# A change to a kernel

A Trainium2 kernel in Tile for eight cores. Each change is traced through the code before it is run; then its result is given, and at the end why.

## The kernel

This version passes the check below. Lines that stand in the diff are not repeated here, as marked.

~~~python
import contextlib
from collections import deque
import numpy as np
import concourse.bass as bass
from concourse import mybir
from concourse.kernels.custom_comms.operand import get_peer_info
from concourse.libnrt import ArmIdentity
F32 = mybir.dt.float32
BF16 = mybir.dt.bfloat16
I32 = mybir.dt.int32
AF = mybir.ActivationFunctionType
ALU = mybir.AluOpType
# ... lines 13 to 18 stand in the diff
T = 4
NE = 4
NH = 16
HD = 32
BN_EPS = 1e-5
LN_EPS = 1e-5
GROUPS = [list(range(8))]
def input_shard_spec():
    return {
        "x": (("core_a", "core_b", "hbm"), None, None),
        "adj": (("core_a", "core_b", "hbm"), None, None),
    }
def kernel(tc, ins, outs):
    nc = tc.nc
    x, adj, out = ins["x"], ins["adj"], outs[0]
    pid = nc.sync.partition_id()
    ident_np = np.eye(128, dtype=np.float32)
    sel_np = np.zeros((128, 16), np.float32)
    for p in range(16):
        sel_np[p, p % 8] = 1.0
    sel_np[0:8, 8] = 1.0
    sel_np[8:16, 9] = 1.0
    sel_np[:, 10:14] = np.arange(4)[None, :]
    ident_d = nc.inline_tensor(ident_np, "ident_f32")
    sel_d = nc.inline_tensor(sel_np, "sel_f32")
    pa_of = {}
    for k in range(128):
        a = ArmIdentity(k, n=128)
        pa_of[a.logical] = a.pa
    with contextlib.ExitStack() as st:
        cp = st.enter_context(tc.sbuf_pool(name="const", bufs=1))
        wp = st.enter_context(tc.sbuf_pool(name="work", bufs=1))
        pp = st.enter_context(tc.sbuf_pool(name="probs", bufs=2))
        sp = st.enter_context(tc.sbuf_pool(name="small", bufs=2))
        ps = st.enter_context(tc.psum_pool(name="ps", bufs=5))
        po = st.enter_context(tc.psum_pool(name="po", bufs=2))
        pf = st.enter_context(tc.psum_pool(name="pf", bufs=1))
        def bank(dt=F32):
            return ps.tile([128, 512 if dt == F32 else 1024], dt, name="s", tag="s")
        def olbank():
# ... lines 59 to 64 stand in the diff
        identf = cp.tile([128, 128], F32, name="identf")
        self32 = cp.tile([128, 16], F32, name="self32")
        rwb = cp.tile([128, T, NE], BF16, name="rwb")
# ... lines 68 to 82 stand in the diff
        nc.vector.memset(ones32[:], 1.0)
        eps = cp.tile([128, 1], F32, name="eps")
        nc.vector.memset(eps[:], LN_EPS)
        identb = cp.tile([128, 128], BF16, name="identb")
        nc.vector.tensor_copy(identb[:], identf[:])
        rwf = cp.tile([128, T, NE], F32, name="rwf")
        nc.vector.tensor_copy(rwf[:], rwb[:])
        def rsqrt_eps(dst, src):
            nc.scalar.activation(dst, src, AF.Ln, bias=eps[:])
            nc.scalar.activation(dst, dst, AF.Exp, scale=-0.5)
        xT = [wp.tile([128, T, N], BF16, name=f"xT{b}", tag=f"X{b}") for b in range(NB)]
        aT = [wp.tile([128, T, N], BF16, name=f"aT{b}", tag=f"D{b}") for b in range(NB)]
        eT = [wp.tile([128, T, N], BF16, name=f"eT{b}") for b in range(NB)]
        oT = [wp.tile([128, T, N], F32, name=f"oT{b}", tag=f"Z{b}") for b in range(NB)]
        tT = [wp.tile([128, T, N], BF16, name=f"tT{b}", tag=f"F{b}") for b in range(NB)]
        wsel = [wp.tile([128, T, D], BF16, name=f"wsel{b}", tag=f"C{b}") for b in range(NB)]
        ST = cp.tile([128, NB, T, 2], F32, name="ST")
        xs = cp.tile([128, NB, T], F32, name="xs")
        sc = cp.tile([128, NB, NE], F32, name="sc")
# ... lines 102 to 120 stand in the diff
                nc.tensor.matmul(
                    spm[:, 0:NE], lhsT=xs[:, b, h : h + 1].to_broadcast([128, 128]), rhs=rwf[:, h, :],
                    start=h == 0, stop=h == T - 1,
                )
            nc.vector.scalar_tensor_tensor(sc[:, b, :], spm[:, 0:NE], 1.0 / N, rbb[:], op0=ALU.mult, op1=ALU.add)
            mx = sp.tile([128, 1], F32, name="mx")
            nc.vector.tensor_reduce(mx[:], sc[:, b, :], axis=AX.X, op=ALU.max)
            pen = sp.tile([128, NE], F32, name="pen")
            nc.vector.tensor_scalar(pen[:], sc[:, b, :], mx[:], 4.0, op0=ALU.is_lt, op1=ALU.mult)
            nc.vector.tensor_tensor(pen[:], pen[:], iota, op=ALU.add)
            mi = sp.tile([128, 1], F32, name="mi")
            nc.vector.tensor_reduce(mi[:], pen[:], axis=AX.X, op=ALU.min)
            nc.vector.tensor_scalar_min(mi[:], mi[:], 3.0)
            nc.vector.tensor_copy(idx[:, b : b + 1], mi[:])
            nc.vector.tensor_scalar(oh[:, b, :], iota, mi[:], None, op0=ALU.is_equal)
            ev = nc.sync.value_load(idx[0:1, b : b + 1], min_val=0, max_val=NE - 1)
            nc.sync.dma_start(
                out=wsel[b][:],
                in_=ins["L0_gnn_expert_w"][bass.ds(ev, 1), :, :].rearrange("e (t p) k -> p (e t) k", p=128),
            )
        def agg(b):
            for h in range(T):
                tps = bank()
                for m in range(T):
                    nc.tensor.matmul(
                        tps[:], lhsT=xn[b][:, m, h * 128 : (h + 1) * 128], rhs=aT[b][:, m, :],
# ... lines 147 to 153 stand in the diff
                    nc.tensor.matmul(
                        ops[:], lhsT=wsel[b][:, h, k * 128 : (k + 1) * 128], rhs=tT[b][:, h, :],
                        start=h == 0, stop=h == T - 1,
                    )
                nc.scalar.activation(oT[b][:, k, :], ops[:], AF.Copy)
# ... lines 159 to 174 stand in the diff
        oha = cp.tile([16, 8, NE], F32, name="oha")
        with tc.collective(replica_groups=GROUPS, shared_outs=[oha[:]], sems=1) as cc:
# ... lines 177 to 185 stand in the diff
        sps = fbank()
        nc.tensor.transpose(sps[0:16, 0:128], ST[:].rearrange("p b t s -> p (b t s)"), identf[:])
        stm = cp.tile([16, 128], F32, name="stm")
        nc.vector.tensor_copy(stm[:], sps[0:16, 0:128])
        sta = cp.tile([16, 8, 128], F32, name="sta")
        with tc.collective(replica_groups=GROUPS, shared_outs=[sta[:]], sems=1) as cc:
# ... lines 192 to 223 stand in the diff
        for a in range(2):
            for b in range(NB):
                gtmp = sp.tile([128, T, NE], F32, name="gtmp")
                nc.vector.tensor_tensor(
                    gtmp[:],
                    gbT[:, a].rearrange("p e t -> p t e"),
                    oh[:, b, :].unsqueeze(1).to_broadcast([128, T, NE]),
                    op=ALU.mult,
                )
# ... lines 233 to 274 stand in the diff
        oTn = [wp.tile([128, T, N], BF16, name=f"oTn{b}", tag=["RWq", "RWk"][b]) for b in range(NB)]
        zT = [wp.tile([128, T, N], BF16, name=f"zT{b}", tag=f"F{b}") for b in range(NB)]
        zs = [wp.tile([128, T, N], BF16, name=f"zs{b}", tag=f"C{b}") for b in range(NB)]
        qT = [wp.tile([128, T, N], BF16, name=f"qT{b}", tag=f"A{b}") for b in range(NB)]
        kT = [wp.tile([128, T, N], BF16, name=f"kT{b}", tag=f"B{b}") for b in range(NB)]
        V = [wp.tile([128, T, D], BF16, name=f"V{b}", tag=f"D{b}") for b in range(NB)]
# ... lines 281 to 318 stand in the diff
            for k in range(T):
                nc.vector.tensor_tensor(zs[b][:, k, :], zT[b][:, k, :], rbc[b][:], op=ALU.mult)
        def qk_mm(b, d, w, f):
            for h in range(T):
                nc.tensor.matmul(
                    f[:], lhsT=wT[w][:, h, d * 128 : (d + 1) * 128], rhs=zT[b][:, h, :], start=h == 0, stop=h == T - 1
                )
        def qk_post(b, d, w, f):
            dst = qT if w == "Wq" else kT
            nc.vector.tensor_tensor(dst[b][:, d, :], f[:], rbc[b][:], op=ALU.mult)
        def v_mm(b, t, f):
            for h in range(T):
                nc.tensor.matmul(
                    f[:], lhsT=zT[b][:, h, t * 128 : (t + 1) * 128], rhs=wT["Wv"][:, h, :], start=h == 0, stop=h == T - 1
                )
        def v_post(b, t, f):
            nc.vector.tensor_scalar(V[b][:, t, :], f[:], rstd[b][:, t : t + 1], None, op0=ALU.mult)
        def wo_mm(b, t, f, ds=range(T), first=True, last=True):
            for d in ds:
                nc.tensor.matmul(
                    f[:], lhsT=oTn[b][:, d, t * 128 : (t + 1) * 128], rhs=wT["Wo"][:, d, :],
                    start=first and d == ds[0], stop=False if not last else d == ds[-1],
                )
        def res_mm(b, t, f):
            for k in range(T):
                nc.tensor.matmul(
# ... lines 345 to 359 stand in the diff
            recv = cc.sems[2 * b + half]
            g = G[b][half]
            t0 = 2 * half
            for arm in tc.SwitchCoreId([POOL], n=128):
                r = arm.logical % 8
                base = arm.logical - r
                root = pa_of[base]
                if r == 0:
                    total = 0
                    for s in range(1, 8):
                        total += get_peer_info(pa_of[base + s], root).peer_dma_mask.bit_count()
                    cc.wait_entry_barrier(synchronizes=[g[:]])
                    cc.wait_inc(recv, total, acquire=[g[:]])
                else:
                    info = get_peer_info(arm.pa, root)
                    cc.remote_dma(
                        g[:, r - 1].rearrange("p t c -> p (t c)"),
                        ob[b][:, t0 : t0 + 2, :].rearrange("p t c -> p (t c)"),
                        remote_sem=recv, pid=info.peer_pid, routing_id=info.peer_routing_id,
                        dma_engine_mask=info.peer_dma_mask,
                    )
            nc.sync.dma_start(out=outv[b, :, 0, t0 : t0 + 2], in_=ob[b][:, t0 : t0 + 2, :], cond=pid == 0)
# ... lines 382 to 399 stand in the diff
        def v_units(b):
            for t in range(T):
                unit(lambda f, t=t: v_mm(b, t, f), lambda f, t=t: v_post(b, t, f))
        def wo_units(b, half, cc):
            for t in (2 * half, 2 * half + 1):
# ... lines 405 to 415 stand in the diff
            b, half, q, mp = groups[g]
            n0 = half * 256
            tiles = [bank() for _ in range(4)]
            for mi in range(2):
                m = 2 * mp + mi
                for j in range(4):
                    nc.tensor.matmul(
                        tiles[j][:, mi * 256 : mi * 256 + 256],
                        lhsT=kT[b][32 * j : 32 * j + 32, q, m * 128 : (m + 1) * 128],
# ... lines 425 to 432 stand in the diff
                )
                if j % 2:
                    nc.vector.tensor_tensor(
                        p2[:, j - 1 : j + 1], p[:, j - 1 : j + 1],
# ... lines 437 to 442 stand in the diff
            if mp == 0:
                ols[g] = olbank()
            ol = ols[g - mp]
            p2 = p2s.pop(g)
            for mi in range(2):
                m = 2 * mp + mi
                for j in range(4):
                    h = 4 * q + j
                    nc.tensor.matmul(
                        ol[32 * j : 32 * j + 32, 0:256], lhsT=V[b][:, m, h * 32 : h * 32 + 32], rhs=p2[:, j, mi, :],
                        start=m == 0, stop=False,
                    )
                for j in range(4):
                    nc.tensor.matmul(
# ... lines 457 to 463 stand in the diff
                nc.vector.tensor_tensor(
                    oTn[b][:, q, half * 256 : half * 256 + 256], ol[:, 0:256], lr[:], op=ALU.mult
                )
        with tc.collective(
# ... lines 468 to 536 stand in the diff
~~~

## The check

Each version is built for the chip and then run in the instruction-level simulator with its race detector on. The run must end, and the outputs must be finite and agree with the reference within bounds. A version can fail by a data race, a semaphore race, a deadlock, NaN or inf, wrong values, a read of memory that it has not written, or a refusal by the build. The simulator fills memory that was never written with NaN and refuses most reads of bytes that still belong to an earlier tile. Tile gives a tile its slot at its first write; tiles of one tag take their slots in the order in which the code first writes them, while other ready work may be reordered; a deadlock over slots is found when the kernel is built.

## Change 1, to the kernel above

~~~diff
--- before.py
+++ after.py
@@ -13,6 +13,9 @@
 AX = mybir.AxisListType
 PE = mybir.EngineType.PE
 POOL = mybir.EngineType.Pool
+ACT = mybir.EngineType.Activation
+DVE = mybir.EngineType.DVE
+SP = mybir.EngineType.SP
 NB = 2
 N = 512
 D = 512
@@ -59,6 +62,7 @@
             return po.tile([128, 512], F32, name="ol", tag="ol")
         def fbank():
             return pf.tile([128, 512], F32, name="f", tag="f")
+        st.enter_context(tc.manual_schedule(engines={PE, ACT, DVE, SP}))
         nc.scalar.preload_act_table_set("natural_log_exp_and_others")
         xn = [wp.tile([128, T, D], BF16, name=f"xn{b}", tag=f"A{b}") for b in range(NB)]
         an = [wp.tile([128, T, N], BF16, name=f"an{b}", tag=f"B{b}") for b in range(NB)]
@@ -68,15 +72,30 @@
         rbb = cp.tile([128, NE], BF16, name="rbb")
         gb = cp.tile([32, 128], BF16, name="gb")
         wraw = {}
-        nc.gpsimd.dma_start(out=identf[:], in_=ident_d[:, :])
+        nc.scalar.dma_start(out=identf[:], in_=ident_d[:, :])
         for b in range(NB):
-            nc.sync.dma_start(out=xn[b][:], in_=x[b].rearrange("(t p) d -> p t d", p=128))
-            nc.scalar.dma_start(out=an[b][:], in_=adj[b].rearrange("(t p) m -> p t m", p=128))
-        nc.gpsimd.dma_start(out=rwb[:], in_=ins["L0_gnn_router_w"][:, :].rearrange("(t p) e -> p t e", p=128))
-        nc.gpsimd.dma_start(out=rbb[:], in_=ins["L0_gnn_router_b"][:].partition_broadcast(128))
+            xv = x[b].rearrange("(t p) d -> p t d", p=128)
+            av_ = adj[b].rearrange("(t p) m -> p t m", p=128)
+            if b == 0:
+                for i in range(2):
+                    nc.sync.dma_start(out=xn[b][:, 2 * i : 2 * i + 2, :], in_=xv[:, 2 * i : 2 * i + 2, :])
+                for i in range(2):
+                    nc.sync.dma_start(out=an[b][:, 2 * i : 2 * i + 2, :], in_=av_[:, 2 * i : 2 * i + 2, :])
+            else:
+                nc.sync.dma_start(out=xn[b][:], in_=xv)
+                nc.sync.dma_start(out=an[b][:], in_=av_)
+        nc.scalar.dma_start(out=rwb[:], in_=ins["L0_gnn_router_w"][:, :].rearrange("(t p) e -> p t e", p=128))
+        nc.scalar.dma_start(out=rbb[:], in_=ins["L0_gnn_router_b"][:].partition_broadcast(128))
         nc.gpsimd.dma_start(out=self32[:], in_=sel_d[:, :])
         nc.gpsimd.dma_start(out=gb[0:16, :], in_=ins["L0_gnn_bn_gamma"][:, :].rearrange("e (t k) -> (e t) k", k=128))
         nc.gpsimd.dma_start(out=gb[16:32, :], in_=ins["L0_gnn_bn_beta"][:, :].rearrange("e (t k) -> (e t) k", k=128))
+        warm = cp.tile([128, 512], BF16, name="warm")
+        nc.vector.memset(warm[:], 0.0)
+        def warm_pe(n):
+            w = olbank()
+            for _ in range(n):
+                nc.tensor.matmul(w[:], lhsT=warm[:, 0:128], rhs=warm[:], start=True, stop=True)
+        warm_pe(9)
         ones_f = cp.tile([128, 128], F32, name="ones_f")
         nc.vector.memset(ones_f[:], 1.0)
         ones32 = cp.tile([128, 32], BF16, name="ones32")
@@ -102,19 +121,22 @@
         oh = cp.tile([128, NB, NE], F32, name="oh")
         idx = cp.tile([128, NB], I32, name="idx")
         iota = self32[:, 10:14]
+        def transpose4(src, outs_, t_outer):
+            order = [(t, h) for t in range(T) for h in range(T)] if t_outer else [(t, h) for h in range(T) for t in range(T)]
+            for t, h in order:
+                nc.tensor.transpose(
+                    outs_[h][:, t * 128 : (t + 1) * 128], src[:, t, h * 128 : (h + 1) * 128], identb[:]
+                )
         def x_transpose(b):
+            tps = [bank(BF16) for _ in range(T)]
+            transpose4(xn[b], tps, b == 0)
             for h in range(T):
-                tp = bank(BF16)
-                for t in range(T):
-                    nc.tensor.transpose(tp[:, t * 128 : (t + 1) * 128], xn[b][:, t, h * 128 : (h + 1) * 128], identb[:])
-                nc.scalar.activation(xT[b][:, h, :], tp[:, 0:512], AF.Copy, accum_out=xs[:, b, h : h + 1])
+                nc.scalar.activation(xT[b][:, h, :], tps[h][:, 0:512], AF.Copy, accum_out=xs[:, b, h : h + 1])
         def adj_transpose(b):
+            tps = [bank(BF16) for _ in range(T)]
+            transpose4(an[b], tps, b == 0)
             for m in range(T):
-                tp = bank(BF16)
-                for t in range(T):
-                    nc.tensor.transpose(tp[:, t * 128 : (t + 1) * 128], an[b][:, t, m * 128 : (m + 1) * 128], identb[:])
-                nc.vector.tensor_copy(aT[b][:, m, :], tp[:, 0:512])
-                nc.scalar.activation(eT[b][:, m, :], tp[:, 0:512], AF.Exp, scale=2.0)
+                nc.vector.tensor_copy(aT[b][:, m, :], tps[m][:, 0:512])
         def route(b):
             spm = fbank()
             for h in range(T):
@@ -147,7 +169,7 @@
                         start=m == 0, stop=m == T - 1,
                     )
                 nc.vector.tensor_copy(tT[b][:, h, :], tps[:])
-        def expert(b):
+        def expert(b, extra_act=None, extra_dve=None):
             for k in range(T):
                 ops = bank()
                 for h in range(T):
@@ -159,16 +181,30 @@
                 bs = sp.tile([128, 6], F32, name="bs")
                 nc.vector.bn_stats(bs[:], oT[b][:, k, :])
                 nc.vector.bn_aggr(ST[:, b, k, :], bs[:])
+                if extra_act:
+                    extra_act(k)
+                if extra_dve:
+                    extra_dve(k)
+        rsw = {w: cp.tile([128, T], F32, name=f"rs{w}") for w in ("Wq", "Wk", "Wv")}
+        def row_mean(w, t):
+            junk = sp.tile([128, D], BF16, name="junk")
+            nc.scalar.activation(junk[:], wraw[w][:, t, :], AF.Copy, scale=1.0 / D, accum_out=rsw[w][:, t : t + 1])
+        def center(w):
+            for t in range(T):
+                nc.vector.tensor_scalar(wraw[w][:, t, :], wraw[w][:, t, :], rsw[w][:, t : t + 1], None, op0=ALU.subtract)
+        def load_w(w):
+            wraw[w] = wp.tile([128, T, D], BF16, name=f"raw{w}", tag=f"R{w}")
+            nc.sync.dma_start(out=wraw[w][:], in_=ins[f"L1_gnn_{w}"][:, :].rearrange("(t p) h -> p t h", p=128))
         x_transpose(0)
         adj_transpose(0)
         route(0)
         agg(0)
+        load_w("Wq")
         x_transpose(1)
         adj_transpose(1)
         route(1)
-        for w in ("Wq", "Wk", "Wv", "Wo"):
-            wraw[w] = wp.tile([128, T, D], BF16, name=f"raw{w}", tag=f"R{w}")
-            nc.sync.dma_start(out=wraw[w][:], in_=ins[f"L1_gnn_{w}"][:, :].rearrange("(t p) h -> p t h", p=128))
+        for w in ("Wk", "Wv", "Wo"):
+            load_w(w)
         ohs = cp.tile([16, NE], F32, name="ohs")
         nc.vector.tensor_scalar(ohs[:], oh[0:16, 0, :], self32[0:16, 8:9], None, op0=ALU.mult)
         nc.vector.scalar_tensor_tensor(ohs[:], oh[0:16, 1, :], self32[0:16, 9:10], ohs[:], op0=ALU.mult, op1=ALU.add)
@@ -177,9 +213,26 @@
             (recv,) = cc.sems
             inc = cc.remote_dma_broadcast_einops(oha[:], ohs[:], remote_sem=recv, repeat="R p f -> S p R f")
             cc.wait_inc(recv, inc, acquire=[oha[:]])
-        expert(0)
+        expert(0, extra_act=lambda k: row_mean("Wq", k))
+        for t in range(T):
+            row_mean("Wk", t)
         agg(1)
-        expert(1)
+        center("Wq")
+        center("Wk")
+        match = cp.tile([16, 8, NB], F32, name="match")
+        mtmp = cp.tile([16, 8, NB, NE], F32, name="mtmp")
+        for b in range(NB):
+            nc.vector.tensor_tensor(
+                mtmp[:, :, b, :], oha[:], oh[0:16, b, :].unsqueeze(1).to_broadcast([16, 8, NE]), op=ALU.mult
+            )
+        nc.vector.tensor_reduce(match[:], mtmp[:], axis=AX.X, op=ALU.add)
+        cps = olbank()
+        nc.tensor.matmul(
+            cps[:, 0:16], lhsT=ones_f[0:16, :], rhs=match[:].rearrange("p r b -> p (r b)"), start=True, stop=True
+        )
+        gps = bank(BF16)
+        nc.tensor.transpose(gps[:, 0:32], gb[:], identb[0:32, 0:32])
+        expert(1, extra_act=lambda k: row_mean("Wv", k))
         sq = cp.tile([128, NB, T], F32, name="sq")
         nc.vector.tensor_tensor(sq[:], ST[:, :, :, 0], ST[:, :, :, 0], op=ALU.mult)
         nc.vector.tensor_tensor(ST[:, :, :, 1], ST[:, :, :, 1], sq[:], op=ALU.add)
@@ -192,32 +245,21 @@
             (recv,) = cc.sems
             inc = cc.remote_dma_broadcast_einops(sta[:], stm[:], remote_sem=recv, repeat="R p f -> S p R f")
             cc.wait_inc(recv, inc, acquire=[sta[:]])
-        match = cp.tile([16, 8, NB], F32, name="match")
-        mtmp = cp.tile([16, 8, NB, NE], F32, name="mtmp")
-        for b in range(NB):
-            nc.vector.tensor_tensor(
-                mtmp[:, :, b, :], oha[:], oh[0:16, b, :].unsqueeze(1).to_broadcast([16, 8, NE]), op=ALU.mult
-            )
-        nc.vector.tensor_reduce(match[:], mtmp[:], axis=AX.X, op=ALU.add)
-        selm = cp.tile([16, 8, NB, 8], F32, name="selm")
-        for b in range(NB):
-            nc.vector.tensor_tensor(
-                selm[:, :, b, :],
-                match[:, :, b].unsqueeze(2).to_broadcast([16, 8, 8]),
-                self32[0:16, 0:8].unsqueeze(1).to_broadcast([16, 8, 8]),
-                op=ALU.mult,
-            )
-        cps = olbank()
-        nc.tensor.matmul(
-            cps[:, 0:16], lhsT=ones_f[0:16, :], rhs=match[:].rearrange("p r b -> p (r b)"), start=True, stop=True
-        )
+        center("Wv")
         cnt = cp.tile([128, NB], F32, name="cnt")
         nc.vector.tensor_reduce(cnt[:], cps[:, 0:16].rearrange("p (r b) -> p b r", b=NB), axis=AX.X, op=ALU.add)
         rcnt = cp.tile([128, NB], F32, name="rcnt")
         nc.vector.tensor_scalar(cnt[:], cnt[:], 0.125, 1.0 / N, op0=ALU.mult, op1=ALU.max)
         nc.vector.reciprocal(rcnt[:], cnt[:])
-        gps = bank(BF16)
-        nc.tensor.transpose(gps[:, 0:32], gb[:], identb[0:32, 0:32])
+        selm = cp.tile([16, 8, NB, 8], F32, name="selm")
+        for b in range(NB):
+            nc.vector.scalar_tensor_tensor(
+                selm[:, :, b, :],
+                match[:, :, b].unsqueeze(2).to_broadcast([16, 8, 8]),
+                rcnt[0:16, b : b + 1],
+                self32[0:16, 0:8].unsqueeze(1).to_broadcast([16, 8, 8]),
+                op0=ALU.mult, op1=ALU.mult,
+            )
         gbT = cp.tile([128, 2, NE, T], F32, name="gbT")
         nc.vector.tensor_copy(gbT[:], gps[:, 0:32].rearrange("p (a e t) -> p a e t", a=2, e=NE))
         gsel = cp.tile([128, 2, NB, T], F32, name="gsel")
@@ -233,42 +275,35 @@
                 nc.vector.tensor_reduce(gsel[:, a, b, :], gtmp[:], axis=AX.X, op=ALU.add)
         wT = {}
         for w in ("Wq", "Wk", "Wv", "Wo"):
-            src = wraw[w]
-            if w != "Wo":
-                rs = cp.tile([128, T], F32, name=f"rs{w}")
-                for t in range(T):
-                    junk = sp.tile([128, D], BF16, name="junk")
-                    nc.scalar.activation(junk[:], src[:, t, :], AF.Copy, scale=1.0 / D, accum_out=rs[:, t : t + 1])
-                for t in range(T):
-                    nc.vector.tensor_scalar(src[:, t, :], src[:, t, :], rs[:, t : t + 1], None, op0=ALU.subtract)
             wT[w] = wp.tile([128, T, D], BF16, name=f"wT{w}")
             for h in range(T):
                 tp = bank(BF16)
                 for t in range(T):
-                    nc.tensor.transpose(tp[:, t * 128 : (t + 1) * 128], src[:, t, h * 128 : (h + 1) * 128], identb[:])
-                if h % 2:
+                    nc.tensor.transpose(tp[:, t * 128 : (t + 1) * 128], wraw[w][:, t, h * 128 : (h + 1) * 128], identb[:])
+                if h == 1:
+                    nc.scalar.activation(wT[w][:, h, :], tp[:, 0:512], AF.Copy)
+                else:
                     nc.vector.tensor_copy(wT[w][:, h, :], tp[:, 0:512])
-                else:
-                    nc.scalar.activation(wT[w][:, h, :], tp[:, 0:512], AF.Copy)
+        for b in range(NB):
+            nc.scalar.activation(eT[b][:], aT[b][:], AF.Exp, scale=2.0)
         pst = fbank()
         for r in range(8):
             nc.tensor.matmul(
                 pst[:, 0:16], lhsT=sta[:, r, :], rhs=selm[:, r].rearrange("p b c -> p (b c)"),
                 start=r == 0, stop=r == 7,
             )
-        mv = cp.tile([128, NB, T, 2], F32, name="mv")
-        for b in range(NB):
-            nc.vector.tensor_scalar(
-                mv[:, b].rearrange("p t s -> p (t s)"), pst[:, b * 8 : b * 8 + 8], rcnt[:, b : b + 1], None, op0=ALU.mult
-            )
+        warm_pe(6)
+        mv = pst[:, 0:16].rearrange("p (b t s) -> p b t s", b=NB, s=2)
         m2 = cp.tile([128, NB, T], F32, name="m2")
-        nc.vector.tensor_tensor(m2[:], mv[:, :, :, 0], mv[:, :, :, 0], op=ALU.mult)
+        mean = cp.tile([128, NB, T], F32, name="mean")
+        nc.vector.tensor_copy(mean[:], mv[:, :, :, 0])
+        nc.vector.tensor_tensor(m2[:], mean[:], mean[:], op=ALU.mult)
         nc.vector.tensor_tensor(m2[:], mv[:, :, :, 1], m2[:], op=ALU.subtract)
         av = cp.tile([128, NB, T], F32, name="av")
         bv = cp.tile([128, NB, T], F32, name="bv")
         rsqrt_eps(av[:], m2[:])
         nc.vector.tensor_tensor(av[:], av[:], gsel[:, 0], op=ALU.mult)
-        nc.vector.tensor_tensor(bv[:], mv[:, :, :, 0], av[:], op=ALU.mult)
+        nc.vector.tensor_tensor(bv[:], mean[:], av[:], op=ALU.mult)
         nc.vector.tensor_tensor(bv[:], gsel[:, 1], bv[:], op=ALU.subtract)
         G = [[wp.tile([128, 7, 2, D], BF16, name=f"G{b}{h}") for h in range(2)] for b in range(NB)]
         ob = [wp.tile([128, T, D], BF16, name=f"ob{b}", tag=["RWv", "RWo"][b]) for b in range(NB)]
@@ -281,38 +316,37 @@
         rstd = [cp.tile([128, T], F32, name=f"rstd{b}") for b in range(NB)]
         rbc = [wp.tile([128, N], F32, name=f"rbc{b}") for b in range(NB)]
         zq = {}
-        def z_compute(b):
-            zq[b] = wp.tile([128, T, N], BF16, name=f"zq{b}", tag="zq")
-            for k in range(T):
-                y = sp.tile([128, N], BF16, name="y")
-                nc.scalar.activation(
-                    y[:], oT[b][:, k, :], AF.Relu, scale=av[:, b, k : k + 1], bias=bv[:, b, k : k + 1]
-                )
-                nc.vector.tensor_tensor(zT[b][:, k, :], y[:], xT[b][:, k, :], op=ALU.add)
-                nc.vector.tensor_tensor(zq[b][:, k, :], zT[b][:, k, :], zT[b][:, k, :], op=ALU.mult)
-        def stats_mm(b, f):
-            for t in range(T):
-                for i, src in enumerate((zT[b], zq[b])):
-                    for k in range(T):
+        def z_tile(b, k):
+            if k == 0:
+                zq[b] = wp.tile([128, T, N], BF16, name=f"zq{b}", tag="zq")
+            y = sp.tile([128, N], BF16, name="y")
+            nc.scalar.activation(y[:], oT[b][:, k, :], AF.Relu, scale=av[:, b, k : k + 1], bias=bv[:, b, k : k + 1])
+            nc.vector.tensor_tensor(zT[b][:, k, :], y[:], xT[b][:, k, :], op=ALU.add)
+            nc.vector.tensor_tensor(zq[b][:, k, :], zT[b][:, k, :], zT[b][:, k, :], op=ALU.mult)
+        def stats_mm(b, f, ks=range(T)):
+            for k in ks:
+                for t in range(T):
+                    for i, src in enumerate((zT[b], zq[b])):
                         nc.tensor.matmul(
                             f[:, 2 * t + i : 2 * t + i + 1], lhsT=src[:, k, t * 128 : (t + 1) * 128],
-                            rhs=ones32[:, 0:1], start=k == 0, stop=k == T - 1,
+                            rhs=ones32[:, 0:1], start=k == 0 and t == 0 and i == 0,
+                            stop=k == T - 1 and t == T - 1 and i == 1,
                         )
-        def stats_post(b, f):
-            mz = cp.tile([128, T, 2], F32, name=f"mz{b}")
+        mzs, vzs = {}, {}
+        def stats_dve(b, f):
+            mz = mzs[b] = cp.tile([128, T, 2], F32, name=f"mz{b}")
             nc.vector.tensor_scalar(mz[:].rearrange("p t i -> p (t i)"), f[:, 0 : 2 * T], 1.0 / D, None, op0=ALU.mult)
-            vz = cp.tile([128, T], F32, name=f"vz{b}")
+            vz = vzs[b] = cp.tile([128, T], F32, name=f"vz{b}")
             nc.vector.tensor_tensor(vz[:], mz[:, :, 0], mz[:, :, 0], op=ALU.mult)
             nc.vector.tensor_tensor(vz[:], mz[:, :, 1], vz[:], op=ALU.subtract)
-            rsqrt_eps(rstd[b][:], vz[:])
-        dgs = {}
-        def diag(b):
-            dgs[b] = cp.tile([128, T, 128], F32, name=f"dg{b}", tag="dg")
-            for t in range(T):
-                nc.vector.tensor_scalar(dgs[b][:, t, :], identf[:], rstd[b][:, t : t + 1], None, op0=ALU.mult)
+        def stats_act(b):
+            rsqrt_eps(rstd[b][:], vzs[b][:])
         def bcast_mm(b, f):
             for t in range(T):
-                nc.tensor.matmul(f[:, t * 128 : (t + 1) * 128], lhsT=ones_f[:], rhs=dgs[b][:, t, :], start=True, stop=True)
+                nc.tensor.matmul(
+                    f[:, t * 128 : (t + 1) * 128], lhsT=rstd[b][:, t : t + 1].to_broadcast([128, 128]), rhs=identf[:],
+                    start=True, stop=True,
+                )
         def bcast_post(b, f):
             nc.vector.tensor_copy(rbc[b][:], f[:])
         def zscale(b):
@@ -345,15 +379,19 @@
                     f[:, k * 128 : (k + 1) * 128], lhsT=zs[b][:, k, t * 128 : (t + 1) * 128], rhs=identb[:],
                     start=k == 0, stop=False,
                 )
-        def ln_post(b, t, f):
+        lnv = {}
+        def ln_dve(b, t, f):
             bs = sp.tile([128, 6], F32, name="lbs")
-            mvt = sp.tile([128, 2], F32, name="mvt")
+            mvt = lnv[b, t] = sp.tile([128, 3], F32, name="mvt")
             nc.vector.bn_stats(bs[:], f[:])
-            nc.vector.bn_aggr(mvt[:], bs[:])
-            rs = sp.tile([128, 1], F32, name="rs")
-            rsqrt_eps(rs[:], mvt[:, 1:2])
+            nc.vector.bn_aggr(mvt[:, 0:2], bs[:])
+        def ln_act(b, t):
+            mvt = lnv[b, t]
+            rsqrt_eps(mvt[:, 2:3], mvt[:, 1:2])
+        def ln_out(b, t, f):
+            mvt = lnv.pop((b, t))
             nc.vector.tensor_scalar(
-                ob[b][:, t, :], f[:], mvt[:, 0:1], rs[:], op0=ALU.subtract, op1=ALU.mult
+                ob[b][:, t, :], f[:], mvt[:, 0:1], mvt[:, 2:3], op0=ALU.subtract, op1=ALU.mult
             )
         outv = out[:, :, :].rearrange("(r b) (t p) c -> b p r t c", b=NB, p=128)
         def send(b, half, cc):
@@ -382,18 +420,34 @@
             for r in range(1, 8):
                 nc.sync.dma_start(out=outv[b, :, r, t0 : t0 + 2], in_=g[:, r - 1], cond=pid == 0)
         units = deque()
-        late = deque()
-        def unit(mm, post):
-            units.append((mm, post))
-        def run_unit():
+        stage = {}
+        def unit(mm, dve, act=None, dve2=None, after=None):
+            units.append((mm, dve, act, dve2, after))
+        def run_pe(g):
+            if stage.get("busy", -9) >= g:
+                return
             if units:
-                mm, post = units.popleft()
+                mm, dve, act, dve2, after = units.popleft()
                 f = fbank()
                 mm(f)
-                late.append(lambda: post(f))
-        def run_late():
-            while late:
-                late.popleft()()
+                stage[g + 1, "dve"] = [(dve, f)]
+                if act:
+                    stage[g + 1, "act"] = act
+                    stage["busy"] = g + 1
+                if dve2:
+                    stage[g + 2, "dve"] = [(dve2, f)]
+                if after:
+                    stage[g + 2, "after"] = after
+        def run_dve(g):
+            for fn, f in stage.pop((g, "dve"), []):
+                fn(f)
+            fn = stage.pop((g, "after"), None)
+            if fn:
+                fn()
+        def run_act(g):
+            fn = stage.pop((g, "act"), None)
+            if fn:
+                fn()
         def qk_units(b, d):
             for w in ("Wk", "Wq"):
                 unit(lambda f, w=w: qk_mm(b, d, w, f), lambda f, w=w: qk_post(b, d, w, f))
@@ -405,11 +459,10 @@
                 def mm(f, t=t):
                     res_mm(b, t, f)
                     wo_mm(b, t, f, first=False)
-                def post(f, t=t):
-                    ln_post(b, t, f)
-                    if t % 2:
-                        send(b, half, cc)
-                unit(mm, post)
+                unit(
+                    mm, lambda f, t=t: ln_dve(b, t, f), lambda t=t: ln_act(b, t), lambda f, t=t: ln_out(b, t, f),
+                    (lambda: send(b, half, cc)) if t % 2 else None,
+                )
         groups = [(b, half, q, mp) for b in range(NB) for half in range(2) for q in range(T) for mp in range(2)]
         p2s, ols = {}, {}
         def scores(g):
@@ -425,8 +478,8 @@
                         rhs=qT[b][32 * j : 32 * j + 32, q, n0 : n0 + 256],
                         start=True, stop=True,
                     )
-            p = pp.tile([128, 4, 2, 256], BF16, name="p")
-            p2 = pp.tile([128, 4, 2, 256], BF16, name="p2")
+            p = pp.tile([128, 4, 2, 256], BF16, name="p", bufs=2)
+            p2 = pp.tile([128, 4, 2, 256], BF16, name="p2", bufs=3)
             for j in range(4):
                 nc.scalar.activation(
                     p[:, j], tiles[j][:].rearrange("p (a n) -> p a n", a=2), AF.Exp, scale=float(D) ** -0.5
@@ -437,6 +490,8 @@
                         eT[b][:, 2 * mp : 2 * mp + 2, n0 : n0 + 256].unsqueeze(1).to_broadcast([128, 2, 2, 256]),
                         op=ALU.mult,
                     )
+                if j == 1:
+                    run_dve(g)
             p2s[g] = p2
         def pv(g):
             b, half, q, mp = groups[g]
@@ -457,7 +512,10 @@
                         ol[32 * j : 32 * j + 32, 256:512], lhsT=ones32[:], rhs=p2[:, j, mi, :],
                         start=False, stop=m == T - 1,
                     )
+        def normalize(g):
+            b, half, q, mp = groups[g]
             if mp == 1:
+                ol = ols.pop(g - 1)
                 lr = sp.tile([128, 256], F32, name="lr")
                 nc.scalar.activation(lr[:], ol[:, 256:512], AF.Ln)
                 nc.scalar.activation(lr[:], lr[:], AF.Exp, scale=-1.0)
@@ -468,69 +526,76 @@
             replica_groups=GROUPS, shared_outs=[G[b][h][:] for b in range(NB) for h in range(2)], sems=4,
             alternate_barrier_sems=True,
         ) as cc:
-            z_compute(0)
-            f = fbank()
-            stats_mm(0, f)
-            stats_post(0, f)
-            diag(0)
-            fk = olbank()
-            qk_mm(0, 0, "Wk", fk)
-            fq = olbank()
-            qk_mm(0, 0, "Wq", fq)
+            fk, fq, f = olbank(), olbank(), fbank()
+            for k in range(T):
+                z_tile(0, k)
+                for w, dst in (("Wk", fk), ("Wq", fq)):
+                    nc.tensor.matmul(dst[:], lhsT=wT[w][:, k, 0:128], rhs=zT[0][:, k, :], start=k == 0, stop=k == T - 1)
+                stats_mm(0, f, [k])
+            stats_dve(0, f)
+            stats_act(0)
             fv = []
             for t in range(T):
                 fv.append(bank())
                 v_mm(0, t, fv[t])
-                if t == 0:
-                    f = fbank()
-                    bcast_mm(0, f)
-                    bcast_post(0, f)
+                if t == 1:
+                    fb = bank()
+                    bcast_mm(0, fb)
+            bcast_post(0, fb)
             qk_post(0, 0, "Wk", fk)
             qk_post(0, 0, "Wq", fq)
             for t in range(T):
                 v_post(0, t, fv[t])
-            z_compute(1)
-            zscale(0)
+            for k in range(T):
+                z_tile(1, k)
             for d in range(1, T):
                 qk_units(0, d)
-            def stats_unit():
-                def post(f):
-                    stats_post(1, f)
-                    diag(1)
-                unit(lambda f: stats_mm(1, f), post)
-                def post2(f):
-                    bcast_post(1, f)
-                    zscale(1)
-                unit(lambda f: bcast_mm(1, f), post2)
-            stats_unit()
+            unit(lambda f: stats_mm(1, f), lambda f: stats_dve(1, f), lambda: stats_act(1))
+            unit(lambda f: bcast_mm(1, f), lambda f: bcast_post(1, f))
             v_units(1)
-            qk_units(1, 0)
-            for g in range(len(groups)):
-                b, half, q, mp = groups[g]
-                if g % 8 == 2 and g >= 8:
-                    blk = g // 8 - 1
-                    wo_units(blk // 2, blk % 2, cc)
-                if g == 12:
-                    for d in range(1, T):
+            for d in range(2):
+                qk_units(1, d)
+            for g in (-2, -1):
+                run_dve(g)
+                run_pe(g)
+            last = len(groups) - 1
+            for g in range(last + 1):
+                if g == 11:
+                    zscale(0)
+                    wo_units(0, 0, cc)
+                    wo2 = units.pop()
+                    for d in (2, 3):
                         qk_units(1, d)
-                run_late()
+                    units.append(wo2)
+                if g in (19, 26):
+                    zscale(1) if g == 19 else None
+                    wo_units((g - 19) // 7, 1 - (g - 19) // 7, cc)
                 scores(g)
-                run_unit()
-                if g:
-                    pv(g - 1)
-            g = len(groups) - 1
-            while units:
-                run_late()
-                run_unit()
-            run_late()
+                run_act(g)
+                if g >= 2:
+                    pv(g - 2)
+                run_pe(g)
+                if g >= 2:
+                    normalize(g - 2)
+            g = last + 1
+            pv(last - 1)
+            while units or (g, "dve") in stage:
+                run_dve(g)
+                run_act(g)
+                run_pe(g)
+                g += 1
             tails = {}
             for t in (2, 3):
                 tails[t] = bank()
                 res_mm(1, t, tails[t])
                 wo_mm(1, t, tails[t], ds=range(0, 3), first=False, last=False)
-            pv(g)
+            pv(last)
+            normalize(last)
             for t in (2, 3):
                 wo_mm(1, t, tails[t], ds=range(3, 4), first=False)
+                ln_dve(1, t, tails[t])
             for t in (2, 3):
-                ln_post(1, t, tails[t])
+                ln_act(1, t)
+            for t in (2, 3):
+                ln_out(1, t, tails[t])
             send(1, 1, cc)
~~~

### Trace

1. Hunks in order.
   - Engine names are added.
   - `tc.manual_schedule(engines={PE, ACT, DVE, SP})` fixes four queues to program order.
   - Loads move: `identf`, `rwb`, `rbb` to the ACT queue, `xn[0]`/`an[0]` in halves. `warm_pe` writes tag `ol`.
   - Transposes take four `s` banks together. `eT` leaves `adj_transpose`.
   - `row_mean`, `center` and `load_w` split the weight preparation. `match`, `cps` and `gps` move before `expert(1)`.
   - `rcnt` folds into `selm`; `mv` becomes a view of `pst`; `mean` is new.
   - `stats_mm` uses one `start`. `bcast_mm` drops `dgs`. The LN tail is split over `mvt[128,3]`.
   - A `stage` table replaces `late`. `p2` gets `bufs=3`. `normalize` is separate. The loop lags by two groups.

2. Loads. Does an ACT-queue load need a cast? The Trainium skill ties DMA casts to GpSimd. `rwb` and `rbb` are BF16. Their DRAM dtype is not printed, but the passing code loads x, adj and every large weight into BF16 from SP, and it widens `rwb` to `rwf` after loading. A bf16 source fits; no cast shows.

3. Warm-up. `warm` is memset on DVE before `warm_pe(9)`. Output `w` is 512 fp32, one bank, `start=True`, PE only. Tag `ol` has two slots; its first writers in order are w, cps, w, fk, fq, and the banks of `pv` follow. `cps` is read by DVE for `cnt`, before anything waits on fk. The second `w` needs only the first one's slot. No cycle.

4. Transposes. `x_transpose(0)` first writes tps[0..3] in order (t=0, h=0..3): four of five slots. `adj_transpose(0)` takes the fifth, then waits for ACT copies, which depend only on finished x transposes. For b=1 the h-outer order also keeps first-write order. 512 bf16 columns per bank fit in [128,1024]. Closed.

5. `eT`. Who writes it before scores? `nc.scalar.activation(eT[b][:], aT[b][:], AF.Exp, scale=2.0)` follows the wT loop. `aT` shares tag D with `V`, whose first write is `v_post`, later. `aT` holds the same bf16 values that the old exp read from PSUM.

6. Weights. `row_mean` for Wq runs in `expert(0)`, Wk after it, Wv in `expert(1)`; `center` comes after each, and the transposes after that. `load_w("Wq")` precedes `expert(0)`. SP order is x, adj, idx0, wsel0, Wq, idx1, wsel1, Wk, Wv, Wo; nothing early waits on something later.

7. `gps` holds one `s` bank across `expert(1)`, leaving four for its four `ops`. The next bank user, Wq's transpose, follows `gbT`'s copy in the code, and that copy needs no later PE work. `match` waits for `oha`, whose send needs the earlier `ohs` and nothing from `match`. No cross-core cycle.

8. BN arithmetic. `rcnt` comes from an all-ones matmul, so each partition holds the same value; scaling `selm[:, :, b, :]` by `rcnt[0:16, b]` equals scaling `pst` columns b*8..b*8+7. The view "(b t s)" with s=2 gives t=4, as `mv` had. Could an instruction take two PSUM inputs? `mean` is copied to SBUF before squaring, and m2's subtract has one PSUM input. Legal.

9. `stats_mm`. Sixteen-odd matmuls interleave k over eight columns of one bank, with one `start` at k=t=i=0. The Trainium skill's PSUM page says the first clears the bank's bits, so the other columns overwrite at k=0 and add at k=1..3. fk and fq are other banks. This is the allowed idiom.

10. `bcast_mm`: out[i,n] = sum over p of rstd[p,t]·ident[p,n] = rstd[n,t], as the diagonal product gave. Banks fv0, fv1, fb, fv2, fv3 make exactly five; `bcast_post` and `v_post` free them before scores(0).

11. Unit schedule by hand. pe(-2), pe(-1): Wk, Wq d=1. pe(0..3): d=2, d=3. pe(4): stats, busy 5. pe(6): bcast. pe(7..10): V(1). At g=11 four qk units remain, then wo t0, qk d=2,3, wo t1.
   - pe(11..14): qk(1,0), qk(1,1). pe(15): wo t0, busy 16. pe(17..20): d=2,3. pe(21): t1; pe(23), pe(25): wo(0,1); pe(27), pe(29): wo(1,0).
   - Is each q ready? d=1 of b=0 posts by dve(0), read by scores(2). d=3 posts by dve(4), read by scores(6). b=1 d=0 posts by 13, read at 16; d=2 posts by 19, read at 20; d=3 posts by 21, read at 22.

12. `pf` has one slot. A wo unit at g is read at dve(g+1) and dve(g+2); `busy` skips pe(g+1), and dve(g+2) precedes pe(g+2). No stage key is overwritten, since the unit at g+2 writes g+3. `after` runs after dve2, so `send(0,0)` is issued at 23 with both ob tiles written, then 27 and 31.

13. oTn readiness. wo(0,0) first runs at 15; group 7 normalizes at 9. wo(0,1) at 23; group 15 at 17. wo(1,0) at 27; group 23 at 25. `zscale(0)` at 11 and `zscale(1)` at 19 precede them, with rbc[1] posted at 7.

14. p2 ring: p2(g) needs p2(g-3) released by pv(g-3), issued in iteration g-1. Three slots suffice. Tag `ol` holds two pairs; `normalize` pops g-1 from `ols` after pv of mp=1.

15. Tail. pv(30) runs, `units` is empty and no stage entry remains at 32. tails[2], tails[3] read d=0..2, whose last normalize(29) ran at g=31. Then pv(31), normalize(31), d=3. Two `mvt` and two `lbs` fit two slots; `mvt[:,2:3]` is written by `ln_act` before `ln_out`.

16. Space per partition, bytes: work 172032 (A, B, X, D, eT, F, C 57344; oT 16384; R 16384; wT 16384; G 57344; rbc 4096; zq 4096). const about 9344 with warm 1024. probs 8192+12288=20480. small 2×3328=6656. Total 208512 against about 212,800: about 4,300 left. It fits.

17. Weighing. No fault was met. The riskiest new accesses are wo's second read of its `fbank` at g+2, closed by `if stage.get("busy", -9) >= g`, and the single-start stats bank, closed by `start=k == 0 and t == 0 and i == 0`. Residual risk lies in the space margin and in how the builder combines manual order with `SwitchCoreId`. The forecast is a pass.

Verdict before the run: it passes the check (chance of passing: 82 in 100).

### Result

The version passed the check.

## Why change 1 passed

A near version read memory that it had not written, or went out of bounds:

~~~text
concourse.bass_interp.WorkerFailure: Worker process crashed during simulation: 1 (exit code 1), 2 (exit code 1), 3 (exit code 1), 4 (exit code 1), 5 (exit code 1), 6 (exit code 1), 7 (exit code 1), 8 (exit code 1)
Worker 1 raised RuntimeError: Attempt to read data for sbuf tensor qT0_690 (id: 107) accessed memory that's potentially conflicting with
- xn0_120 (line 67, id: 6)
(The other workers' errors are in this exception's `raised`, and on stderr.)
~~~

From that version to this one:

~~~diff
--- before.py
+++ after.py
@@ -425,5 +425,5 @@
             units.append((mm, dve, act, dve2, after))
         def run_pe(g):
-            if stage.get("busy", -1) >= g:
+            if stage.get("busy", -9) >= g:
                 return
             if units:
@@ -554,17 +554,21 @@
             unit(lambda f: bcast_mm(1, f), lambda f: bcast_post(1, f))
             v_units(1)
-            qk_units(1, 0)
+            for d in range(2):
+                qk_units(1, d)
+            for g in (-2, -1):
+                run_dve(g)
+                run_pe(g)
             last = len(groups) - 1
             for g in range(last + 1):
-                if g % 8 == 3 and g >= 8:
-                    blk = g // 8 - 1
-                    if blk == 0:
-                        zscale(0)
-                    if blk == 1:
-                        zscale(1)
-                    wo_units(blk // 2, blk % 2, cc)
-                if g == 13:
-                    for d in range(1, T):
+                if g == 11:
+                    zscale(0)
+                    wo_units(0, 0, cc)
+                    wo2 = units.pop()
+                    for d in (2, 3):
                         qk_units(1, d)
+                    units.append(wo2)
+                if g in (19, 26):
+                    zscale(1) if g == 19 else None
+                    wo_units((g - 19) // 7, 1 - (g - 19) // 7, cc)
                 scores(g)
                 run_act(g)
~~~

The easiest place to break is the just-in-time projection of qT and kT. `scores(g)` first issues matmuls reading `qT[b][32 * j : 32 * j + 32, q, ...]`, and only at `if j == 1:` calls `run_dve(g)`. A post in that call is therefore too late for group g itself.

Here `for g in (-2, -1):` issues Wk and Wq of d=1 before the loop. Wk is posted by dve(-1) and Wq by dve(0), ahead of `scores(2)`, the first reader. Wq of d=2 posts at 2 (read at 4) and d=3 at 4 (read at 6).

For b=1, `for d in range(2):` and the inserted d=2,3 units post Wq at 13, 15, 19 and 21. The reads come at 16, 18, 20 and 22.

The near version lacked that prelude. pe(0) ran Wk and pe(1) Wq of d=1, so Wq posted in dve(2), after the matmuls of `scores(2)`. qT shares `tag=f"A{b}"` with xn, so the read met `xn0`, as the message says; that the d=1 block was the one read is likely, not printed. Its d=1 of b=1 would also have come after `scores(18)` (not run).

The rule comes from the code and message: reads must follow writes in program order.

On a chip. No chip run of this version is shown, and a pass in the simulator leaves that open.

The trace in hindsight. The forecast was right. Step 11 decided it: its hand-run gives "d=1 of b=0 posts by dve(0), read by scores(2)", the margin the near version lacked. Step 17 then ranked other accesses as riskiest.

Step 2 is false in "loads x, adj and every large weight into BF16 from SP": the passing code loads adj with `nc.scalar.dma_start(out=an[b][:]...`. Step 9 is false in "Sixteen-odd matmuls": 4 k by 4 t by 2 i is 32. Neither changes the finding.

The space sum of step 16 recounts to 208512. The pass settles for the simulator the doubt over space and over manual order with `SwitchCoreId`. Step 2 rested on a DRAM dtype that is not printed.

To carry over. When projections become units drained inside a software-pipelined loop, compute for each tile block the iteration whose post writes it and check that this post stands before the first matmul reading it, noting where within the iteration the post runs.
